# A change to a kernel

A Trainium2 kernel in raw Bass. Each change is traced through the code before it is run; then its result is given, and at the end why.

## The inputs

The reference program's inputs, by name, type and shape:

~~~text
x: float32 [8, 128, 512]
ctx_1024: float32 [8, 2048, 512]
L0_xattn_Wq: float32 [512, 16, 64]
L0_xattn_bq: float32 [16, 64]
L0_xattn_Wk: float32 [512, 16, 64]
L0_xattn_bk: float32 [16, 64]
L0_xattn_Wv: float32 [512, 16, 64]
L0_xattn_bv: float32 [16, 64]
L0_xattn_Wo: float32 [16, 64, 512]
L0_xattn_bo: float32 [512]
L0_attn_Wq: float32 [512, 512]
L0_attn_bq: float32 [512]
L0_attn_Wk: float32 [512, 512]
L0_attn_bk: float32 [512]
L0_attn_Wv: float32 [512, 512]
L0_attn_bv: float32 [512]
L0_attn_Wo: float32 [512, 512]
L0_attn_bo: float32 [512]
L0_ffn_wg: float32 [512, 8]
L0_ffn_W1: float32 [8, 512, 2048]
L0_ffn_b1: float32 [8, 2048]
L0_ffn_W2: float32 [8, 2048, 512]
L0_ffn_b2: float32 [8, 512]
~~~

## The kernel

This version passes the check below. Parts that the changes do not touch are left out, as marked.

~~~python
import concourse.bass as bass
from concourse import mybir
from contextlib import ExitStack
F32 = mybir.dt.float32
F32R = mybir.dt.float32r
I32 = mybir.dt.int32
U32 = mybir.dt.uint32
ALU = mybir.AluOpType
ACT = mybir.ActivationFunctionType
AX = mybir.AxisListType
P = 128
B = 8
D = 512
DT = D // P
TOK = B * P
S = 2048
# ... lines 17 to 46 left out
def cross_attention(nc, ctx, wk_split, wv_split, q_split, bk, ident, o_parts, row_scale, shared, early, xo, x_bv, aw, used,
# ... lines 48 to 53 left out
    def fill_no(m, last=False):
# ... lines 55 to 58 left out
    with es:
        sb = lambda n, s, d: es.enter_context(nc.sbuf_tensor(n, s, d))
        ps = lambda n, s, d: es.enter_context(nc.psum_tensor(n, s, d))
# ... lines 62 to 79 left out
        pS = ps("scores", [P, S], F32)
        pJ = ps("fills", [P, 2, 512], F32)
        pT = ps("probsT_ps", [P, 4, P], F32)
        pO = ps("o_ps", [P, 512], F32)
# ... lines 84 to 258 left out
            def transpose(b, h, j, alone):
                pe.wait_ge(exped, 64 * b + 4 * h + j + 1)
                if alone and 4 * h + j > 16 * (XG - 1):
                    pe.wait_ge(pt_lo, 64 * b + 4 * h + j - 1)
                elif h or j:
                    pe.wait_ge(pt_lo, 64 * b + 4 * h + j)
                for k in range(4):
                    last = nc.tensor.transpose(turned_bank(alone, j)[:, k, :], probs[:, P * (4 * j + k):P * (4 * j + k) + P], ident[:, :])
                last.then_inc(transposed, 1)
# ... lines 268 to 330 left out
        def _(act):
            def fill_hi_ctx(no, bk_, u):
                act.wait_ge(filled, no + 1)
                nc.scalar.copy(ctx_hi[:, :, P * u:P * u + P],
                               pJ[:, bk_, :].rearrange("p (t s) -> p t s", t=DT)).then_inc(fill_hi, 1)
            def fill_hi_vk(no, bk_, g, i, j):
                act.wait_ge(filled, no + 1)
                if i < 2:
                    n = 2 * (4 * i + j)
                    nc.scalar.copy(values[:, g % 2, n:n + 2, :, 0:DK],
# ... lines 341 to 354 left out
            def copy_o(b, h):
                act.wait_ge(weighed, 64 * b + 4 * h + 4)
                act.wait_ge(o_added, 16 * b + h + 1)
                nc.scalar.copy(o_copy[:, :], pO[:, 0:2 * P]).then_inc(o_copied, 1)
            def batch(b, last):
                for g in range(XG):
                    more = not (last and g == XG - 1)
                    for i in range(4):
                        h = 4 * g + i
                        for j in range(4):
# ... lines 365 to 372 left out
                            nc.scalar.copy(probsT[:, j % 2, :, 0, :], turned_bank(not more, j)).then_inc(pt_hi, 1)
# ... lines 374 to 488 left out
def prepare(nc, x, wq, bq, wk, wv, ident, wk_split, wv_split, q_split, used):
    es = ExitStack()
    with es:
        sb = lambda n, s, d: es.enter_context(nc.sbuf_tensor(n, s, d))
        ps = lambda n, s, d: es.enter_context(nc.psum_tensor(n, s, d))
# ... lines 494 to 510 left out
        pt = ps("p_pt", [P, 2, 512], F32)
        pq = ps("p_pq", [P, 4, 512], F32)
# ... lines 513 to 531 left out
        def _(sp):
# ... lines 533 to 538 left out
            for part, ready in enumerate((w_hi, w_lo)):
                sp.wait_ge(ready, 2)
                sp.dma_start(wk_split[part], w_p[:, 0, part, :, :].bitcast(F32)).then_inc(w_out, 16)
# ... lines 542 to 614 left out
        def _(act):
            def hi(t):
                act.wait_ge(turned, t + 1)
                nc.scalar.copy(xT[:, 0, :, P * t:P * t + P], pt[:, t % 2, :].rearrange("p (c s) -> p c s", c=DT)).then_inc(x_hi, 1)
            def weights_hi(c):
                act.wait_ge(wq_in, 16)
                cols = slice(512 * c, 512 * c + 512)
                nc.scalar.copy(wq_p[:, 0, :, cols], raw[:, 1, :, cols]).then_inc(wq_hi, 1)
            def other_hi(n):
# ... lines 624 to 627 left out
                nc.scalar.copy(w_p[:, k, 0, :, cols], raw[:, 0, :, cols]).then_inc(w_hi, 1)
# ... lines 629 to 638 left out
            for n in range(16):
# ... lines 640 to 643 left out
                if n == 7:
                    act.wait_ge(w_lo, 4)
                    for part in range(2):
                        act.dma_start(wv_split[part], w_p[:, 1, part, :, :].bitcast(F32)).then_inc(w_out, 16)
# ... lines 648 to 680 left out
E = 8
F = 2048
CAP = 161
# ... lines 684 to 687 left out
NM = B * SH
ITERS = 20
def self_attention(nc, x, x_bo, o_parts, row_scale, early, shared_space, bq, bk, bv, wo, bo, ident, x1, route, wg, b1, b2, buf,
                   weights, first_weights, used):
    es = ExitStack()
    with es:
        sb = lambda n, s, d, e=es: e.enter_context(nc.sbuf_tensor(n, s, d))
        ps = lambda n, s, d, e=es: e.enter_context(nc.psum_tensor(n, s, d))
# ... lines 696 to 702 left out
        def four(n):
            return bass.ds(4 * n, 4)
        def over(t, n):
            return t[:, four(n)].unsqueeze(2).to_broadcast([P, 4, P])
# ... lines 707 to 713 left out
        with half:
            with ExitStack() as s1:
# ... lines 716 to 721 left out
                pR = ps("a_pR", [P, 2, 2, 4, P], F32, s1)
                pY = ps("a_pY", [P, 2, D], F32, s1)
                pB = ps("a_pB", [P, D], F32, s1)
# ... lines 725 to 819 left out
                def _(act):
                    for b in range(B):
# ... lines 822 to 824 left out
                        nc.scalar.copy(rsx[:, :, :].rearrange("p a (u k) -> p (a u) k", u=2),
                                       early.rs[:, b, :].unsqueeze(2).to_broadcast([P, XH, DK])).then_inc(widened, 1)
                        if b in (0, 2, 4):
                            act.wait_ge(early.w_in, 48)
                            nc.scalar.copy(w_p[:, b // 2, 0, :, :], early.w[:, b // 2, :, :]).then_inc(w_hi, 1)
# ... lines 830 to 832 left out
            with ExitStack() as s2:
# ... lines 834 to 840 left out
                pt = ps("b_pt", [P, 2, DT, P], F32, s2)
                pw = ps("b_pw", [P, 2, 512], F32, s2)
                pL = ps("b_pL", [P, 2, 4, P], F32, s2)
# ... lines 844 to 903 left out
                def _(act):
                    def hi(t):
                        act.wait_ge(x_turned, t + 1)
                        nc.scalar.copy(xT[:, 0, :, P * t:P * t + P], pt[:, t % 2, :, :]).then_inc(x_hi, 1)
                    def queries_keys(n):
                        hf, s, a = n // 8, n // 4 % 2, n % 4
                        act.wait_ge(made, n + 1)
                        nc.scalar.activation((q_sb, k_sb)[s][:, a, 512 * hf:512 * hf + 512], pw[:, n % 2, :], ACT.Identity,
                                             bias=bq8[:, a:a + 1] if s == 0 else bqk[:, 1, a:a + 1],
                                             scale=DK ** -0.5 if s == 0 else 1.0).then_inc(qk_out, 1)
                    def exp(n):
                        act.wait_ge(shifted, n + 1)
                        if n >= 2:
                            act.wait_ge(summed, n - 1)
                        nc.scalar.activation(ex[:, n % 2, :, :], lm[:, four(n), :], ACT.Exp).then_inc(exped, 1)
                    for t in range(4):
                        hi(t)
                    for n in range(8):
                        queries_keys(n)
                        if n < 4:
                            hi(4 + n)
                    for n in range(8):
                        queries_keys(8 + n)
                        if n:
                            exp(n - 1)
                    for n in range(7, NQ):
                        exp(n)
                    act.wait_ge(summed, NQ)
                    nc.scalar.activation(ls[:, :], s_[:, :], ACT.Ln).then_inc(logged, 1)
                @block.vector
                def _(dve):
                    step = chain(dve, step_done)
                    def first(n):
                        dve.wait_ge(logits, n + 1)
                        step(nc.vector.tensor_reduce(nm[:, four(n)], pL[:, n % 2, :, :], AX.X, ALU.max, negate=True))
                        nc.vector.tensor_tensor(lm[:, four(n), :], pL[:, n % 2, :, :], over(nm, n), ALU.add).then_inc(shifted, 1)
                    def sums(n):
                        dve.wait_ge(exped, n + 1)
                        nc.vector.tensor_reduce(s_[:, four(n)], ex[:, n % 2, :, :], AX.X, ALU.add).then_inc(summed, 1)
                    def normalise(t):
                        if t >= 2:
                            dve.wait_ge(x_turned, t - 1)
                        nc.vector.tensor_scalar(xn[:, t % 2, :], x1[:, t, :], mv[:, t, 0:1], rstd[:, t:t + 1],
                                                ALU.subtract, ALU.mult).then_inc(normed, 1)
                    def lo(t):
                        dve.wait_ge(x_hi, t + 1)
                        nc.vector.tensor_tensor(xT[:, 1, :, P * t:P * t + P], pt[:, t % 2, :, :],
                                                xT[:, 0, :, P * t:P * t + P].bitcast(F32), ALU.subtract).then_inc(x_lo, 1)
                    def values(b):
                        dve.wait_ge(made, 16 + b + 1)
                        nc.vector.tensor_tensor(v_sb[:, b, :], pw[:, b % 2, :], bvb[:, :], ALU.add).then_inc(v_out, 1)
                    normalise(0)
                    normalise(1)
                    for t in range(B):
                        if t + 2 < B:
                            normalise(t + 2)
                        lo(t)
                    for n in range(NQ):
                        if n >= 8:
                            values(n - 8)
                        first(n)
                        if n:
                            sums(n - 1)
                    sums(NQ - 1)
        nc.clear_and_free_semaphores(used)
        nc.all_engine_barrier()
        used.clear()
        bo_sb = sb("s_bo", [P, D], F32)
        wo_sb = sb("s_wo", [P, DT, D], F32)
        wo_p = sb("s_wop", [P, 2, DT, D], F32R)
        wo_in, wo_hi, wo_lo = sem("s_wo_in"), sem("s_wo_hi"), sem("s_wo_lo")
        r32 = sb("s_r32", [P, NM], F32)
        c32 = sb("s_c32", [P, NM], F32)
        with ExitStack() as s3:
            at_p = sb("c_atp", [P, 3, NM, P], BF16, s3)
            a_p = sb("c_ap", [P, 3, NM, P], BF16, s3)
            r_p = sb("c_rp", [P, NM, 3], BF16, s3)
            c_p = sb("c_cp", [P, NM, 3], BF16, s3)
            tot = sb("c_tot", [P, NM], F32, s3)
            left = sb("c_left", [P, NM], F32, s3)
            with ExitStack() as s4:
                la = sb("c_la", [P, 2, 4, P], F32, s4)
                rest_t = sb("c_rest_t", [P, 2, 4, P], F32, s4)
                ident_b = sb("c_ident", [P, P], BF16, s4)
                nm2 = sb("c_nm2", [P, NM], F32, s4)
                pLT = ps("c_pLT", [P, 2, 4, P], F32, s4)
                pA = ps("c_pA", [P, 2, 4, 4, P], BF16, s4)
                normed, turned, maxed, exped = (sem(n) for n in ("c_normed", "c_turned", "c_maxed", "c_exped"))
                t_part1, t_rest, t_part2, t_part3 = (sem(n) for n in ("c_t_part1", "c_t_rest", "c_t_part2", "c_t_part3"))
                made, a_turned, a_first, a_rest = (sem(n) for n in ("c_made", "c_a_turned", "c_a_first", "c_a_rest"))
                block = s4.enter_context(nc.Block())
                def each_step(*works):
                    for n in range(NQ + 6):
                        for work, lag in works:
                            if 0 <= n - lag < NQ:
                                work(n - lag, (n - lag) % 2, n - lag >= 2)
                @block.sync
                def _(sp):
                    sp.dma_start(wo_sb[:, :, :], wo.rearrange("(t p) d -> p t d", p=P)).then_inc(wo_in, 16)
                    sp.dma_start(bo_sb[:, :], bo.rearrange("(a d) -> a d", a=1).to_broadcast([P, D])).then_inc(wo_in, 16)
                @block.gpsimd
                def _(pool):
                    def rows(n, buf, reused):
                        if reused:
                            pool.wait_ge(turned, n - 1)
                        nc.gpsimd.tensor_tensor(la[:, buf, :, :], AT[:, four(n), :], over(ls, n), ALU.subtract).then_inc(normed, 1)
                    def t_third(n, buf, reused):
                        pool.wait_ge(t_part2, n + 1)
                        nc.gpsimd.tensor_tensor(at_p[:, 2, four(n), :], rest_t[:, buf, :, :], at_p[:, 1, four(n), :],
                                                ALU.subtract).then_inc(t_part3, 1)
                    each_step((rows, 0), (t_third, 3))
                @block.tensor
                def _(pe):
                    def turn(n, buf, reused):
                        pe.wait_ge(normed, n + 1)
                        if reused:
                            pe.wait_ge(exped, n - 1)
                        for k in range(4):
                            last = nc.tensor.transpose(pLT[:, buf, k, :], la[:, buf, k, :], ident[:, :])
                        last.then_inc(turned, 1)
                    def turn_back(n, buf, reused):
                        pe.wait_ge(t_part3, n + 1)
                        if reused:
                            pe.wait_ge(a_first, n - 1)
                            pe.wait_ge(a_rest, n - 1)
                        for part in range(3):
                            for k in range(4):
                                last = nc.tensor.transpose(pA[:, buf, part, k, :], at_p[:, part, 4 * n + k, :], ident_b[:, :])
                        last.then_inc(a_turned, 1)
                    pe.wait_ge(made, 1)
                    each_step((turn, 0), (turn_back, 4))
                @block.scalar
                def _(act):
                    def exp(n, buf, reused):
                        act.wait_ge(maxed, n + 1)
                        for k in range(4):
                            m = bass.ds(4 * n + k, 1)
                            last = nc.scalar.activation(AT[:, m, :], pLT[:, buf, k:k + 1, :], ACT.Exp,
                                                        bias=nm2[:, m], accum_out=tot[:, m])
                        last.then_inc(exped, 1)
                    def t_first(n, buf, reused):
                        act.wait_ge(exped, n + 1)
# ... lines 1046 to 1052 stand in the diff
                    def maxima(n, buf, reused):
                        dve.wait_ge(turned, n + 1)
                        nc.vector.tensor_reduce(nm2[:, four(n)], pLT[:, buf, :, :], AX.X, ALU.max, negate=True).then_inc(maxed, 1)
                    def t_second(n, buf, reused):
                        dve.wait_ge(t_part1, n + 1)
                        if reused:
                            dve.wait_ge(t_part3, n - 1)
                        nc.vector.tensor_tensor(rest_t[:, buf, :, :], AT[:, four(n), :], at_p[:, 0, four(n), :],
                                                ALU.subtract).then_inc(t_rest, 1)
                        dve.wait_ge(t_rest, n + 1)
# ... lines 1063 to 1069 stand in the diff
                NG, GM = 2, NM // 2
                pV = ps("c_pV", [P, NG, 512], F32, s5)
                zero = sb("c_zero", [P, D], F32, s5)
                zeroed, zero_out = sem("c_zeroed"), sem("c_zero_out")
                r_sums, r_ready = sem("c_r_sums"), sem("c_r_ready")
                c_sums, c_ready = sem("c_c_sums"), sem("c_c_ready")
                step_done, first_done = sem("c_step"), sem("c_first")
                STEPS = 5 * 2 * NG
                block = s5.enter_context(nc.Block())
                @block.tensor
                def _(pe):
                    def products(g, mats, vec, done):
                        for k in range(GM):
                            m = GM * g + k
                            for n in range(3):
                                last = nc.tensor.matmul(pV[:, g, 4 * k:4 * k + 3], mats[:, n, m, :], vec[:, m, :],
                                                        start=n == 0, stop=n == 2)
                        last.then_inc(done, 1)
                    with pe.Fori(0, ITERS - 1) as it:
                        for g in range(NG):
                            pe.wait_ge(c_ready, NG * it + g + 1)
                            products(g, at_p, c_p, r_sums)
                        for g in range(NG):
                            pe.wait_ge(r_ready, NG * it + g + 1)
                            products(g, a_p, r_p, c_sums)
                @block.sync
                def _(sp):
                    sp.wait_ge(zeroed, 1)
                    rows = E * CAP
                    for r in range(0, rows, P):
                        n = min(P, rows - r)
                        sp.dma_start(buf[r:r + n, :], zero[0:n, :]).then_inc(zero_out, 16)
                    sp.wait_ge(zero_out, 16 * -(-rows // P))
                @block.scalar
                def _(act):
                    act.wait_ge(wo_in, 32)
                    nc.scalar.copy(wo_p[:, 0, :, :], wo_sb[:, :, :]).then_inc(wo_hi, 1)
                @block.gpsimd
                def _(pool):
                    nc.gpsimd.memset(zero[:, :], 0.0).then_inc(zeroed, 1)
                    pool.wait_ge(wo_hi, 1)
                    nc.gpsimd.tensor_tensor(wo_p[:, 1, :, :], wo_sb[:, :, :], wo_p[:, 0, :, :].bitcast(F32),
                                            ALU.subtract).then_inc(wo_lo, 1)
                @block.vector
                def _(dve):
                    def invert(it, no, g, sums, v32, v_p, ready):
                        s = slice(GM * g, GM * g + GM)
                        base = STEPS * it + 5 * no
                        dve.wait_ge(sums, NG * it + g + 1)
                        nc.vector.tensor_reduce(tot[:, s], pV[:, g, 0:4 * GM].rearrange("p (m n) -> p m n", n=4)[:, :, 0:3],
                                                AX.X, ALU.add).then_inc(step_done, 1)
                        dve.wait_ge(step_done, base + 1)
                        nc.vector.reciprocal(v32[:, s], tot[:, s]).then_inc(step_done, 1)
                        dve.wait_ge(step_done, base + 2)
                        nc.vector.tensor_copy(v_p[:, s, 0], v32[:, s]).then_inc(step_done, 1)
                        dve.wait_ge(step_done, base + 3)
                        nc.vector.tensor_tensor(left[:, s], v32[:, s], v_p[:, s, 0], ALU.subtract).then_inc(step_done, 1)
                        dve.wait_ge(step_done, base + 4)
                        nc.vector.tensor_copy(v_p[:, s, 1], left[:, s]).then_inc(step_done, 1)
                        dve.wait_ge(step_done, base + 5)
                        nc.vector.tensor_tensor(v_p[:, s, 2], left[:, s], v_p[:, s, 1], ALU.subtract).then_inc(ready, 1)
                    step = chain(dve, first_done)
                    step(nc.vector.reciprocal(c32[:, :], tot[:, :]))
                    step(nc.vector.tensor_copy(c_p[:, :, 0], c32[:, :]))
                    step(nc.vector.tensor_tensor(left[:, :], c32[:, :], c_p[:, :, 0], ALU.subtract))
                    step(nc.vector.tensor_copy(c_p[:, :, 1], left[:, :]))
                    nc.vector.tensor_tensor(c_p[:, :, 2], left[:, :], c_p[:, :, 1], ALU.subtract).then_inc(c_ready, NG)
                    with dve.Fori(0, ITERS - 1) as it:
                        for g in range(NG):
                            invert(it, g, g, r_sums, r32, r_p, r_ready)
                        for g in range(NG):
                            invert(it, NG + g, g, c_sums, c32, c_p, c_ready)
        for n in first_weights:
            weights.make(n)
        with ExitStack() as s6:
            cv = sb("d_cv", [P, 2, D], F32, s6)
            stats = sb("d_stats", [P, B, 6], F32, s6)
            o = sb("d_o", [P, 2, D], F32, s6)
            oT = sb("d_oT", [P, 2, 2, DT, P], F32R, s6)
            mv = sb("d_mv", [P, B, 2], F32, s6)
# ... lines 1150 to 1175 left out
            pO = ps("d_pO", [P, 2, D], F32, s6)
            pt = ps("d_pt", [P, 2, DT, P], F32, s6)
            pY = ps("d_pY", [P, 2, D], F32, s6)
            pX = ps("g_pX", [P, DT, P], F32, s6)
            pg = ps("g_pg", [P, 3, B, E], F32, s6)
# ... lines 1181 to 1206 left out
            def _(pool):
# ... lines 1208 to 1219 left out
                for t in range(B):
                    nc.gpsimd.indirect_dma_start(buf[:, :], bass.IndirectOffsetOnAxis(ap=route.slot[:, t:t + 1], axis=0),
# ... lines 1222 to 1366 left out
            def _(act):
                def turn_out(t):
# ... lines 1369 to 1371 left out
                    nc.scalar.copy(xT[:, t % 2, :, :], pX[:, :, :]).then_inc(turned_out, 1)
# ... lines 1373 to 1375 left out
                for b in range(B):
# ... lines 1377 to 1379 left out
                    nc.scalar.copy(oT[:, b % 2, 0, :, :], pt[:, b % 2, :, :]).then_inc(o_hi, 1)
# ... lines 1381 to 1388 left out
                nc.scalar.copy(route.b1T[:, :], pX[:, 0, :]).then_inc(b_out, 1)
                nc.scalar.copy(route.b2T[:, :], pX[:, 1, 0:E * DT]).then_inc(b_out, 1)
# ... lines 1391 to 1414 left out
def experts(nc, x2, route, weights, ident, buf, ybuf, out, used):
    es = ExitStack()
    with es:
        sb = lambda n, s, d, e=es: e.enter_context(nc.sbuf_tensor(n, s, d))
        ps = lambda n, s, d, e=es: e.enter_context(nc.psum_tensor(n, s, d))
# ... lines 1420 to 1423 left out
        with ExitStack() as s2:
# ... lines 1425 to 1430 left out
            ph = ps("f_ph", [P, UB, 512], F32, s2)
            py = ps("f_py", [P, DB, 512], F32, s2)
            pt = ps("f_pt", [P, 2, 512], F32, s2)
# ... lines 1434 to 1439 left out
            def _(sp):
                def rows_load(e):
                    sp.dma_start(eb[:, 0, :], buf[e * CAP:e * CAP + P, :]).then_inc(eb_in, 16)
                    sp.dma_start(eb[0:OVER, 1, :], buf[e * CAP + P:e * CAP + CAP, :]).then_inc(eb_in, 16)
# ... lines 1444 to 1529 left out
            def _(act):
                def results_out(e):
# ... lines 1532 to 1534 left out
                    nc.scalar.copy(y[:, 0, :], pt[:, 0, :]).then_inc(y_first, 1)
# ... lines 1536 to 1589 left out
def perceiver(nc, x, ctx_1024, xWq, xbq, xWk, xbk, xWv, xbv, xWo, xbo, aWq, abq, aWk, abk, aWv, abv, aWo, abo,
              wg, W1, b1, W2, b2, out):
    scratch = lambda name, shape: nc.dram_tensor(name, shape, F32, kind="Internal").ap()
# ... lines 1593 to 1597 left out
    buf = scratch("expert_rows", [E * CAP + TOK, D])
    ybuf = scratch("expert_results", [E * CAP, D])
    used = []
    with nc.sbuf_tensor("ident", [P, P], F32) as ident:
        prepare(nc, x, xWq, xbq, xWk, xWv, ident, wk_split, wv_split, q_split, used)
        shared_space, small = ExitStack(), ExitStack()
        shared_space.enter_context(nc.sbuf_tensor("shared", [P, 2 * DT * S], F32, side="right"))
# ... lines 1605 to 1609 left out
        with ExitStack() as kept:
# ... lines 1611 to 1616 left out
            self_attention(nc, x, xbo, o_parts, row_scale, early, shared_space, abq, abk, abv, aWo, abo, ident, x12, route,
                           wg, b1, b2, buf, weights, (0,), used)
            weights.make(1)
            experts(nc, x12, route, weights, ident, buf, ybuf, out, used)
# ... lines 1621 to 1638 left out
~~~

## The check

Each version is built for the chip and then run in the instruction-level simulator with its race detector on. The run must end, and the outputs must be finite and agree with the reference within bounds. A version can fail by a data race, a semaphore race, a deadlock, NaN or inf, wrong values, a read of memory that it has not written, or a refusal by the build. The simulator fills memory that was never written with NaN and refuses most reads of bytes that still belong to an earlier tile.

## Change 1, to the kernel above

~~~diff
--- before.py
+++ after.py
@@ -1046,7 +1046,7 @@
                         nc.scalar.copy(at_p[:, 0, four(n), :], AT[:, four(n), :]).then_inc(t_part1, 1)
                     def a_copy(n, buf, reused):
                         act.wait_ge(a_turned, n + 1)
-                        nc.scalar.copy(a_p[:, 0:2, four(n), :], pA[:, buf, 0:2, :, :]).then_inc(a_first, 1)
+                        nc.scalar.copy(a_p[:, 0, four(n), :], pA[:, buf, 0, :, :]).then_inc(a_first, 1)
                     each_step((exp, 0), (t_first, 0), (a_copy, 4))
                 @block.vector
                 def _(dve):
@@ -1063,7 +1063,7 @@
                         nc.vector.tensor_copy(at_p[:, 1, four(n), :], rest_t[:, buf, :, :]).then_inc(t_part2, 1)
                     def a_copy(n, buf, reused):
                         dve.wait_ge(a_turned, n + 1)
-                        nc.vector.tensor_copy(a_p[:, 2, four(n), :], pA[:, buf, 2, :, :]).then_inc(a_rest, 1)
+                        nc.vector.tensor_copy(a_p[:, 1:3, four(n), :], pA[:, buf, 1:3, :, :]).then_inc(a_rest, 1)
                     nc.vector.tensor_copy(ident_b[:, :], ident[:, :]).then_inc(made, 1)
                     each_step((maxima, 0), (t_second, 1), (a_copy, 5))
             with ExitStack() as s5:
~~~

### Trace

1. The diff, hunk by hunk.
 - Hunk 1, scalar `a_copy`: the source shrinks from `pA[:, buf, 0:2, :, :]` to `pA[:, buf, 0, :, :]`, and the destination from `a_p[:, 0:2, four(n), :]` to `a_p[:, 0, four(n), :]`. It still waits on `a_turned` and increments `a_first`.
 - Hunk 2, vector `a_copy`: the source grows from part 2 to `pA[:, buf, 1:3, :, :]`, and the destination to `a_p[:, 1:3, four(n), :]`. It still waits on `a_turned` and increments `a_rest`.

2. Coverage of `a_p`. Scalar writes part 0 and vector writes parts 1 and 2, so for every n the three parts are written once. The destinations are disjoint. `products(g, a_p, r_p, c_sums)` reads n = 0, 1, 2 in the following Block, so no byte goes unwritten.

3. Legality. Vector reads bf16 from PSUM and writes bf16 to SBUF with pattern [P, 2, 4, 128], the shape the scalar copy had before. There is one PSUM tensor input. The Trainium skill allows reads of any dtype at an element-aligned address. Shapes agree on both sides.

4. Bank arithmetic. `pA = ps("c_pA", [P, 2, 4, 4, P], BF16, s4)`: one part is 4 × 128 × 2 = 1024 bytes, and one buf is 4 parts, 4096 bytes, or two 2 KiB banks. `pLT` in front of it is 2 × 4 × 128 × 4 = 4096 bytes, a whole number of banks. With a bank-aligned start, parts 0 and 1 share the buf's first bank, and part 2 and the unused part 3 share the second. Before the change, scalar read parts 0:2 (first bank) and vector read part 2 (second bank). Now scalar reads part 0 in the first bank and vector reads part 1 in the first bank and part 2 in the second.

5. Could the start be shifted by half a bank, making the new split clean? Then parts 1 and 2 would share a bank, and the old split 0:2 against 2 would have collided. The padding of three used parts to four also fits the aligned layout.

6. Does reading by both engines matter? The Trainium skill's PSUM page states that two different engines on one bank × quadrant at once raise `PSUM_COLLISION`, ScalarE read with VectorE read included, even at disjoint columns. Both operands cover all 128 partitions, hence all quadrants. The question becomes whether anything orders the two copies.

7. First trip, n = 0, buf 0. Scalar runs it in step 4 after `exp(4)` and `t_first(4)`, waiting `a_turned` ≥ 1. Vector runs it in step 5 after `maxima(5)` and `t_second(4)`, also waiting `a_turned` ≥ 1. `t_second(4)` waits `t_part1` ≥ 5, set by scalar's `t_first(4)`, which stands before scalar's `a_copy(0)`. That does not cover the copy. `maxima(5)` waits `turned` ≥ 6; `turn(5)` waits `exped` ≥ 4, which is earlier still. No wait by vector reaches `a_first`, and none by scalar reaches `a_rest`.

8. Middle trip, n = 6. `turn_back(6)` waits `a_first` ≥ 5 and `a_rest` ≥ 5, meaning copies up to n = 4. It protects buf 0 from being overwritten early, but says nothing about the two copies of n = 6 relative to each other. The vector lag of 5 merely makes overlap less likely while `t_second` still runs in front.

9. Last trips. The `values(n - 8)` loop, with B = 8, suggests NQ = 16; the SH line is left out, and the argument does not need it. For n = NQ - 1, vector's step NQ + 4 has neither `maxima` nor `t_second`, and scalar's step NQ + 3 has neither `exp` nor `t_first`. Each engine has only `wait_ge(a_turned, NQ)` before the copy. `turn_back(NQ-1)` itself needs both copies of NQ - 3. The same increment releases both engines, so reads of the same bank can start together unless one is still busy with its previous copy.

10. Remaining places. `turn_back` still waits for both `a_first` and `a_rest`, so TensorE does not overwrite a buf being read; the other buf is in other banks. Counts still rise by one per copy, so no deadlock or semaphore change appears. `pLT` reads by scalar and vector remain ordered through `maxed`.

11. Weighing. Values, counts and legality hold. The one fault is the unordered pair, scalar on part 0 and vector on part 1 of the same bank, present on every n and best exposed at the tail. The forecast is a PSUM bank conflict reported as a data race.

Verdict before the run: it fails with a data race (chance of passing: 7 in 100).

### Result

The version failed with a data race.

~~~text
PsumBankConflict: PSUM bank conflict (core 0): DVE READ(c_pA) and the earlier Activation READ(c_pA) both use PSUM bank 2, partitions 0-31, and nothing orders them: the earlier instruction is Activation instruction #2161 and engine DVE is only synchronized with Activation instructions through #2160.
Prior Instruction I-30104 : ACT TensorCopy wait:S[c_a_turned]>=1 out=[dt.bfloat16@c_ap_set:[[24576, 128], [1, 512]]] in=[dt.bfloat16@c_pA_set:[[4096, 128], [1, 512]]]  update:S[c_a_first]++1
Current Instruction I-30251 : DVE TensorCopy wait:S[c_a_turned]>=1 out=[dt.bfloat16@c_ap_set+8192:[[24576, 128], [8192, 2], [1, 512]]] in=[dt.bfloat16@c_pA_set+512:[[4096, 128], [1, 1024]]]  update:S[c_a_rest]++1
~~~

## Trying a fix

Steps 4, 7 and 9 found it: Activation #2161 reads part 0 and DVE part 1, at +512 elements (1024 bytes), in bank 2, both after `a_turned` >= 1, while DVE is synchronized only through #2160. Part 1 must leave that bank; the unused fourth slot allows this without a wait.

~~~diff
--- before.py
+++ after.py
@@ -1029,5 +1029,5 @@
                         for part in range(3):
                             for k in range(4):
-                                last = nc.tensor.transpose(pA[:, buf, part, k, :], at_p[:, part, 4 * n + k, :], ident_b[:, :])
+                                last = nc.tensor.transpose(pA[:, buf, (0, 2, 3)[part], k, :], at_p[:, part, 4 * n + k, :], ident_b[:, :])
                         last.then_inc(a_turned, 1)
                     pe.wait_ge(made, 1)
@@ -1064,5 +1064,5 @@
                     def a_copy(n, buf, reused):
                         dve.wait_ge(a_turned, n + 1)
-                        nc.vector.tensor_copy(a_p[:, 1:3, four(n), :], pA[:, buf, 1:3, :, :]).then_inc(a_rest, 1)
+                        nc.vector.tensor_copy(a_p[:, 1:3, four(n), :], pA[:, buf, 2:4, :, :]).then_inc(a_rest, 1)
                     nc.vector.tensor_copy(ident_b[:, :], ident[:, :]).then_inc(made, 1)
                     each_step((maxima, 0), (t_second, 1), (a_copy, 5))
~~~

Scalar reads slot 0 in a buf's first bank; vector reads slots 2 and 3 in its second, banks 2 and 3 for buf 0. `turn_back` fills exactly those slots, so part values reach `a_p` unchanged. Both reuse waits still protect the buf, and no count or space total changes. The remaining risk is an index slip leaving a slot unwritten: slot 1 is now the idle one and nobody reads it. A pass is very likely. Chance of passing: 96 in 100.

The patched version passed the check.

The run confirms that the printed check accepts the new slots; the patched version was not run on a chip. The patch cures the fault: part 1 leaves scalar's bank, no wait is added, and scalar still copies part 0 while vector copies parts 1 and 2. It gives up neither the overlap nor any of the change, and `pA` keeps its size. The two hunks were tested together only.

## Why change 1 failed

The rule stands in the Trainium skill's PSUM page: overlapping ScalarE and VectorE reads of one bank × quadrant raise `PSUM_COLLISION` and can return wrong data, so on a chip the copies could do both whenever they overlap (not run). Before the change the split between scalar and vector fell on the bank boundary, which made a wait between the copies unnecessary.

The trace in hindsight. The forecast was right, and by the reported cause. Step 4 decided it with its byte arithmetic, and step 7 with its search for a wait by vector that reaches the scalar copy. Recounted, `maxima(5)` does need `turned` ≥ 6, `turn(5)` needs `exped` ≥ 4, and `t_second(4)` needs `t_part1` ≥ 5; the scalar instructions behind these waits, `exp(3)` and `t_first(4)`, both precede that copy. The first trip already settles the question; step 9's tail overlap is not needed, since the checker reports missing order rather than observed overlap. The bank-aligned start that step 4 assumed agrees with the named bank, and the patched version, which rests on the same layout, passed. Step 9's NQ = 16 is an inference from the printed `values(n - 8)` loop, and the argument does not need it, as the step said.

To carry over. When copies out of a PSUM tile are redistributed between ScalarE and VectorE, compute in bytes which 2 KiB bank each slice falls in and note which 32-partition quadrants it covers. Then look for waits that order any two engines that now share a bank in the same quadrant, even if both only read.
